# Re-interleaving of the first attention's software pipeline: order of scores, queries, value products and output projection on TensorE, with matching reorders on ScalarE, VectorE and the weight-load queue

A Trainium2 kernel in raw Bass, reviewed for correctness before it was run.

## The reference

~~~python
import numpy as np
import jax
import jax.numpy as jnp
def _softmax(x, axis=-1):
    return jax.nn.softmax(x, axis=axis)
def _gelu(x):
    return jax.nn.gelu(x, approximate=True)
def _silu(x):
    return jax.nn.silu(x)
def _sigmoid(x):
    return jax.nn.sigmoid(x)
def _layernorm(x, axis=-1, eps=1e-05):
    m = jnp.mean(x, axis=axis, keepdims=True)
    v = jnp.var(x, axis=axis, keepdims=True)
    return (x - m) / jnp.sqrt(v + eps)
def _scatter_add(tgt, idx, src, axis=0):
    return tgt.at[idx].add(src)
def _segment_sum(src, seg, n):
    return jax.ops.segment_sum(src, seg, n)
kernel_name = 'mk_decoder_preln_d1_seqx_r8_1fa57f'
def setup_inputs(seed: int=0):
    np.random.seed(seed)
    _w = jnp.asarray
    def _rec_inputs():
        import jax
        import jax.numpy as jnp
        _rk = jax.random.key(seed)
        x = 7.22e-05 + 1 * jax.random.normal(jax.random.fold_in(_rk, 1), (8, 128, 512), jnp.float32)
        _lenS = 128 - jax.random.randint(jax.random.fold_in(_rk, 7), (8,), 0, max(1, 128 // 4) + 1, jnp.int32)
        _lenS2 = 128 - jax.random.randint(jax.random.fold_in(_rk, 8), (8,), 0, max(1, 128 // 4) + 1, jnp.int32)
        _ctx_4096P = jax.random.normal(jax.random.fold_in(_rk, 11), (8, 16, 512), jnp.float32)
        _ctx_4096c = jax.random.dirichlet(jax.random.fold_in(_rk, 511), 0.3 * jnp.ones((16,), jnp.float32), (8, 128))
        _ctx_4096t = jnp.einsum('bsk,bkd->bsd', _ctx_4096c, _ctx_4096P)
        _ctx_4096t = _ctx_4096t * jax.lax.rsqrt(jnp.mean(jnp.square(_ctx_4096t)) + 1e-12) * 0.953939
        ctx_4096 = 4.13588e-05 + 0.999923 * (_ctx_4096t + 0.3 * jax.random.normal(jax.random.fold_in(_rk, 611), (8, 128, 512), jnp.float32))
        _validS = jnp.arange(128)[None, :] < _lenS[:, None]
        _validS2 = jnp.arange(128)[None, :] < _lenS2[:, None]
        _causal = jnp.tril(jnp.ones((128, 128), dtype=bool))
        mask_BxSxS2_bk0 = jnp.logical_not(jnp.broadcast_to(_validS2[:, None, :], (8, 128, 128)))
        return (x, ctx_4096, mask_BxSxS2_bk0)
    x, ctx_4096, mask_BxSxS2_bk0 = _rec_inputs()
    def _L0_attn_setup():
        import jax, jax.numpy as jnp
        import numpy as np
        import math
        DIM, NH, NKV, HD = (512, 32, 8, 128)
        BLOCK, NBLK, TOPK = (32, 128, 16)
        def apply_rope(x, cos, sin):
            b, l, h, d = x.shape
            xr = x.reshape(b, l, h, d // 2, 2)
            xe, xo = (xr[..., 0], xr[..., 1])
            c = cos[None, :, None, :]
            s = sin[None, :, None, :]
            oe = xe * c - xo * s
            oo = xe * s + xo * c
            return jnp.stack([oe, oo], axis=-1).reshape(b, l, h, d)
        key = jax.random.key(seed)
        ks = jax.random.split(key, 8)
        x = jax.random.normal(ks[0], (1, 1, DIM), dtype=jnp.float32)
        start_pos = 512
        inv_freq = 1.0 / 500000.0 ** (np.arange(0, HD, 2, dtype=np.float32) / HD)
        ang = np.float32(start_pos) * inv_freq
        freqs_cos = jnp.asarray(np.cos(ang))[None, :]
        freqs_sin = jnp.asarray(np.sin(ang))[None, :]
        sc = 0.02
        wq = jax.random.normal(ks[1], (NH * HD, DIM), dtype=jnp.float32) * sc
        wk = jax.random.normal(ks[2], (NKV * HD, DIM), dtype=jnp.float32) * sc
        wv = jax.random.normal(ks[3], (NKV * HD, DIM), dtype=jnp.float32) * sc
        wo = jax.random.normal(ks[4], (DIM, NH * HD), dtype=jnp.float32) * sc
        k_cache = jax.random.normal(ks[5], (NBLK, BLOCK, NKV, HD), dtype=jnp.float32)
        v_cache = jax.random.normal(ks[6], (NBLK, BLOCK, NKV, HD), dtype=jnp.float32)
        block_idx = jnp.sort(jax.random.randint(ks[7], (TOPK,), 0, NBLK, dtype=jnp.int32))
        return {'x': x, 'freqs_cos': freqs_cos, 'freqs_sin': freqs_sin, 'wq': wq, 'wk': wk, 'wv': wv, 'wo': wo, 'k_cache': k_cache, 'v_cache': v_cache, 'block_idx': block_idx}
    _L0_attn_all = _L0_attn_setup()
    _L0_attn_in = {k: v for k, v in _L0_attn_all.items() if k in ('freqs_cos', 'freqs_sin', 'wq', 'wk', 'wv', 'wo', 'k_cache', 'v_cache', 'block_idx')}
    del _L0_attn_all
    def _L0_xattn_setup():
        import jax, jax.numpy as jnp
        import numpy as np
        B, LQ, LK, D, H, DH = (2, 128, 128, 512, 32, 128)
        EPS = 1e-05
        def _rmsnorm(x, weight):
            var = jnp.mean(jnp.square(x), axis=-1, keepdims=True)
            return x * jax.lax.rsqrt(var + EPS) * weight
        key = jax.random.key(seed)
        ks = jax.random.split(key, 8)
        scale = 0.02
        return {'hidden_states': jax.random.normal(ks[0], (B, LQ, D), jnp.float32), 'key_value_states': jax.random.normal(ks[1], (B, LK, D), jnp.float32), 'attention_mask': jax.random.randint(ks[2], (B, LQ, LK), 0, 2) > 0, 'position_bias': jax.random.normal(ks[3], (H, LQ, LK), jnp.float32), 'ln_weight': jnp.ones((D,), jnp.float32), 'w_q': jax.random.normal(ks[4], (H * DH, D), jnp.float32) * scale, 'w_k': jax.random.normal(ks[5], (H * DH, D), jnp.float32) * scale, 'w_v': jax.random.normal(ks[6], (H * DH, D), jnp.float32) * scale, 'w_out': jax.random.normal(ks[7], (D, H * DH), jnp.float32) * scale}
    _L0_xattn_all = _L0_xattn_setup()
    _L0_xattn_in = {k: v for k, v in _L0_xattn_all.items() if k in ('position_bias', 'ln_weight', 'w_q', 'w_k', 'w_v', 'w_out')}
    del _L0_xattn_all
    def _L0_ffn_setup():
        import jax, jax.numpy as jnp
        import numpy as np
        D_MODEL = 512
        D_FF = 4 * D_MODEL
        B, S = (2, 256)
        key = jax.random.key(seed)
        kx, k1, kb1, k2, kb2 = jax.random.split(key, 5)
        s1 = 1.0 / np.sqrt(D_MODEL)
        s2 = 1.0 / np.sqrt(D_FF)
        return {'x': jax.random.normal(kx, (B, S, D_MODEL), dtype=jnp.float32), 'W1': jax.random.normal(k1, (D_MODEL, D_FF), dtype=jnp.float32) * s1, 'b1': jax.random.normal(kb1, (D_FF,), dtype=jnp.float32) * 0.01, 'W2': jax.random.normal(k2, (D_FF, D_MODEL), dtype=jnp.float32) * s2, 'b2': jax.random.normal(kb2, (D_MODEL,), dtype=jnp.float32) * 0.01}
    _L0_ffn_all = _L0_ffn_setup()
    _L0_ffn_in = {k: v for k, v in _L0_ffn_all.items() if k in ('W1', 'b1', 'W2', 'b2')}
    del _L0_ffn_all
    return {'x': x, 'ctx_4096': ctx_4096, 'mask_BxSxS2_bk0': mask_BxSxS2_bk0, 'L0_attn_freqs_cos': _L0_attn_in['freqs_cos'], 'L0_attn_freqs_sin': _L0_attn_in['freqs_sin'], 'L0_attn_wq': _L0_attn_in['wq'], 'L0_attn_wk': _L0_attn_in['wk'], 'L0_attn_wv': _L0_attn_in['wv'], 'L0_attn_wo': _L0_attn_in['wo'], 'L0_attn_k_cache': _L0_attn_in['k_cache'], 'L0_attn_v_cache': _L0_attn_in['v_cache'], 'L0_attn_block_idx': _L0_attn_in['block_idx'], 'L0_xattn_position_bias': _L0_xattn_in['position_bias'], 'L0_xattn_ln_weight': _L0_xattn_in['ln_weight'], 'L0_xattn_w_q': _L0_xattn_in['w_q'], 'L0_xattn_w_k': _L0_xattn_in['w_k'], 'L0_xattn_w_v': _L0_xattn_in['w_v'], 'L0_xattn_w_out': _L0_xattn_in['w_out'], 'L0_ffn_W1': _L0_ffn_in['W1'], 'L0_ffn_b1': _L0_ffn_in['b1'], 'L0_ffn_W2': _L0_ffn_in['W2'], 'L0_ffn_b2': _L0_ffn_in['b2']}
def reference(x, ctx_4096, mask_BxSxS2_bk0, L0_attn_freqs_cos, L0_attn_freqs_sin, L0_attn_wq, L0_attn_wk, L0_attn_wv, L0_attn_wo, L0_attn_k_cache, L0_attn_v_cache, L0_attn_block_idx, L0_xattn_position_bias, L0_xattn_ln_weight, L0_xattn_w_q, L0_xattn_w_k, L0_xattn_w_v, L0_xattn_w_out, L0_ffn_W1, L0_ffn_b1, L0_ffn_W2, L0_ffn_b2):
    import jax
    import jax.numpy as jnp
    def _L0_attn_ref(x, freqs_cos, freqs_sin, wq, wk, wv, wo, k_cache, v_cache, block_idx):
        import jax, jax.numpy as jnp
        import numpy as np
        import math
        DIM, NH, NKV, HD = (512, 32, 8, 128)
        BLOCK, NBLK, TOPK = (32, 128, 16)
        def apply_rope(x, cos, sin):
            b, l, h, d = x.shape
            xr = x.reshape(b, l, h, d // 2, 2)
            xe, xo = (xr[..., 0], xr[..., 1])
            c = cos[None, :, None, :]
            s = sin[None, :, None, :]
            oe = xe * c - xo * s
            oo = xe * s + xo * c
            return jnp.stack([oe, oo], axis=-1).reshape(b, l, h, d)
        b, l, _ = x.shape
        n_rep = NH // NKV
        q = (x @ wq.T).reshape(b, l, NH, HD)
        k = (x @ wk.T).reshape(b, l, NKV, HD)
        v = (x @ wv.T).reshape(b, l, NKV, HD)
        q = apply_rope(q, freqs_cos, freqs_sin)
        k = apply_rope(k, freqs_cos, freqs_sin)
        k_sel = k_cache[block_idx].reshape(-1, NKV, HD)
        v_sel = v_cache[block_idx].reshape(-1, NKV, HD)
        k_full = jnp.concatenate([k_sel, k[0]], axis=0)
        v_full = jnp.concatenate([v_sel, v[0]], axis=0)
        k_full = jnp.repeat(k_full.transpose(1, 0, 2)[None], n_rep, axis=1)
        v_full = jnp.repeat(v_full.transpose(1, 0, 2)[None], n_rep, axis=1)
        qh = q.transpose(0, 2, 1, 3)
        scores = jnp.einsum('bhld,bhtd->bhlt', qh, k_full) / math.sqrt(HD)
        attn = jax.nn.softmax(scores, axis=-1)
        out = jnp.einsum('bhlt,bhtd->bhld', attn, v_full)
        out = out.transpose(0, 2, 1, 3).reshape(b, l, NH * HD)
        return out @ wo.T
    def _L0_xattn_ref(hidden_states, key_value_states, attention_mask, position_bias, ln_weight, w_q, w_k, w_v, w_out):
        import jax, jax.numpy as jnp
        import numpy as np
        B, LQ, LK, D, H, DH = (2, 128, 128, 512, 32, 128)
        EPS = 1e-05
        def _rmsnorm(x, weight):
            var = jnp.mean(jnp.square(x), axis=-1, keepdims=True)
            return x * jax.lax.rsqrt(var + EPS) * weight
        x = _rmsnorm(hidden_states, ln_weight)
        b, lq, _ = x.shape
        lk = key_value_states.shape[1]
        h_q = (x @ w_q.T).reshape(b, lq, H, DH)
        h_k = (key_value_states @ w_k.T).reshape(b, lk, H, DH)
        h_v = (key_value_states @ w_v.T).reshape(b, lk, H, DH)
        score = jnp.einsum('bqhd,bkhd->bhqk', h_q, h_k)
        score = score + position_bias[None]
        m = attention_mask[:, None]
        score = jnp.where(m, score, -jnp.inf)
        score = jax.nn.softmax(score, axis=-1)
        score = jnp.where(m, score, 0.0)
        attn = jnp.einsum('bhqk,bkhd->bqhd', score, h_v).reshape(b, lq, H * DH)
        out = attn @ w_out.T
        return hidden_states + out
    def _L0_ffn_ref(x, W1, b1, W2, b2):
        import jax, jax.numpy as jnp
        import numpy as np
        D_MODEL = 512
        D_FF = 4 * D_MODEL
        B, S = (2, 256)
        orig_shape = x.shape
        flat_x = x.reshape(-1, D_MODEL)
        h = jax.nn.gelu(flat_x @ W1 + b1)
        y = h @ W2
        y = jnp.nan_to_num(y, nan=0.0, posinf=0.0, neginf=0.0)
        return y.reshape(orig_shape) + b2
    x = x + _L0_attn_ref(_layernorm(x, axis=-1), L0_attn_freqs_cos, L0_attn_freqs_sin, L0_attn_wq, L0_attn_wk, L0_attn_wv, L0_attn_wo, L0_attn_k_cache, L0_attn_v_cache, L0_attn_block_idx)
    x = x + _L0_xattn_ref(_layernorm(x, axis=-1), ctx_4096, mask_BxSxS2_bk0, L0_xattn_position_bias, L0_xattn_ln_weight, L0_xattn_w_q, L0_xattn_w_k, L0_xattn_w_v, L0_xattn_w_out)
    x = x + _L0_ffn_ref(_layernorm(x, axis=-1), L0_ffn_W1, L0_ffn_b1, L0_ffn_W2, L0_ffn_b2)
    return x
_drawn_inputs = setup_inputs
def setup_inputs(seed=0):
    import zlib
    import numpy as np
    out = dict(_drawn_inputs(seed))
    spreads = {'L0_xattn_ln_weight': (1.0, 0.6)}
    factors = {'L0_attn_freqs_cos': 2.672,
     'L0_attn_freqs_sin': 3.798,
     'L0_attn_wk': 8.0,
     'L0_attn_wv': 5.979,
     'L0_ffn_b1': 36.181,
     'L0_ffn_b2': 25.298,
     'L0_attn_k_cache': 8.0,
     'L0_attn_v_cache': 8.0}
    for name, (base, spread) in spreads.items():
        noise = np.random.default_rng([zlib.crc32(name.encode()), seed]).standard_normal(out[name].shape)
        drawn = base * np.exp(spread * noise) if base else spread * noise
        out[name] = jnp.asarray(drawn.astype(out[name].dtype))
    for name, factor in factors.items():
        out[name] = (out[name] * factor).astype(out[name].dtype)
    return out
~~~

## The kernel before

This version passed the check below.

Parts that the change does not touch are left out, as marked.

~~~python
from contextlib import ExitStack
import concourse.bass as bass
from concourse import mybir
F32 = mybir.dt.float32
F32R = mybir.dt.float32r
U8 = mybir.dt.uint8
I32 = mybir.dt.int32
ALU = mybir.AluOpType
ACT = mybir.ActivationFunctionType
AX_X = mybir.AxisListType.X
P = 128
B, D = 8, 512
C = D // P
TOK = B * P
HALF = TOK // 2
NH, NKV = 32, 8
REP = NH // NKV
TOPK, BLOCK, NBLK = 16, 32, 128
T = TOPK * BLOCK + P
KT = T // P
KB = T // BLOCK
TH = T // 2
FF = 4 * D
NF = FF // P
UNITS = 2 * NH
FUNITS = 2 * NF
SCALE = float(P) ** -0.5
EPS = 1e-5
NEG = -1e30
def decoder_layer(nc, x, ctxT, mask, fcos, fsin, wq, wk, wv, wo, kc, vc, bidx,
                  xbias, lnw, xwq, xwk, xwv, xwo, w1, b1, w2, b2, out):
    with ExitStack() as ctx:
        def sb(stack, name, shape, dt=F32):
            return stack.enter_context(nc.sbuf_tensor(name, shape, dt))
        def pair(stack, name, shape):
            return sb(stack, name + "_hi", shape, F32R), sb(stack, name + "_lo", shape, F32R)
        def sem(name):
            return ctx.enter_context(nc.semaphore(name))
        xacc = sb(ctx, "xacc", [P, B, D])
        xT_hi, xT_lo = pair(ctx, "xT", [P, C, TOK])
        WX = 2 * C * P
# ... lines 42 to 126 left out
        bank = ctx.enter_context(nc.psum_tensor("bank", [P, 8, 512], F32))
# ... lines 128 to 133 left out
        L = {}
# ... lines 135 to 185 left out
        KV_BANK = (4, 5, 4, 6)
        LAST1 = 4 * UNITS
        TURN = 16 * 16
# ... lines 189 to 198 left out
        def _(sp):
# ... lines 200 to 208 left out
            sp.dma_start(kv_raw[:, 1], wk[1]).then_inc(s_kvraw[1], 16)
            sp.dma_start(kv_raw[:, 2], wv[0]).then_inc(s_kvraw[2], 16)
            sp.wait_ge(s_idx_in, 16)
            blks = []
            for t in range(TOPK):
                blk = sp.value_load(idx_sb[0:1, t:t + 1], min_val=0, max_val=NBLK - 1)
                blks.append(blk)
                sp.dma_start(K_all[:, t], kc[bass.ds(blk, 1)].rearrange("a d g t -> (a d) g t"))\
                  .then_inc(s_kcache, 16)
                if t == 1:
                    sp.dma_start(kv_raw[:, 3], wv[1]).then_inc(s_kvraw[3], 16)
                if t == 3:
                    sp.dma_start(wq_raw[:, 1], wq[1]).then_inc(s_wqraw[1], 16)
            for t, blk in enumerate(blks):
                r = BLOCK * (t % (P // BLOCK))
                sp.dma_start(V_all[r:r + BLOCK, t // (P // BLOCK), :],
                             vc[bass.ds(blk, 1)].rearrange("a t n -> (a t) n")).then_inc(s_vcache, 16)
            for h in range(2):
                sp.dma_start(wo_raw[:, h], wo[h]).then_inc(s_woraw[h], 16)
            sp.wait_ge(a["rot"], 1)
            sp.dma_start(wq_raw[:, 0], wq[2]).then_inc(s_wqraw[0], 16)
            def a_turn(n, it, u):
                sp.wait_ge(a["turned"], 4 * n + 4)
                if not isinstance(n, int) or n > 1:
                    sp.wait_ge(a["pv"], n - 1)
                for i in range(4):
                    for j in range(4):
                        sp.dma_start(pT_lo[j * 32:(j + 1) * 32, u % 2, i].bitcast(F32),
                                     probT[i * 32:(i + 1) * 32, u % 2, j]).then_inc(s_pT[u % 2], 16)
            def a_load(it, u):
                if u % 2:
                    return
                h, hp = it * 4 + u // 2, (u // 2) % 2
                if not isinstance(h, int) or h + 3 < NH:
                    sp.wait_ge(a["rot"], h + 2)
                    sp.dma_start(wq_raw[:, (hp + 1) % 2],
                                 wq[bass.ds(h + 3, 1)].rearrange("a p c n -> (a p) c n"))\
                      .then_inc(s_wqraw[(hp + 1) % 2], 16)
                if not isinstance(h, int) or h + 2 < NH:
                    sp.wait_ge(a["wohi"], h + 1)
                    sp.wait_ge(a["wolo"], h + 1)
                    sp.dma_start(wo_raw[:, hp], wo[bass.ds(h + 2, 1)].rearrange("a p n -> (a p) n"))\
                      .then_inc(s_woraw[hp], 16)
            def c_first(n):
                if n == UNITS - 6:
                    sp.wait_ge(a["Vlo"], NH // 2)
                    for ch in range(2):
                        sp.dma_start(c_raw[:, ch, :], ctxT[:, ch, :]).then_inc(s_ctx[ch], 16)
                    sp.wait_ge(a["rot"], NH)
                    sp.dma_start(xwv_raw[:, :, :], xwv[0]).then_inc(s_xvraw, 16)
                if UNITS - 4 <= n < UNITS - 2:
                    ch = n - (UNITS - 6)
                    sp.wait_ge(s_clo, ch - 1)
                    sp.dma_start(c_raw[:, ch % 2, :], ctxT[:, ch, :]).then_inc(s_ctx[ch % 2], 16)
            sp.wait_ge(s_ktr, 2)
            a_turn(0, 0, 0)
            a_load(0, 0)
            for u in range(1, 9):
                a_turn(u, 0, u)
                a_load(0, u)
            with sp.Fori(1, 7) as it:
                for u in range(1, 9):
                    a_turn(it * 8 + u, it, u)
                    a_load(it, u)
            for u in range(1, 8):
                if u == 7:
                    sp.wait_ge(a["S"], LAST1)
                    sp.dma_start(xwk_raw[:, 0], xwk[0]).then_inc(s_xraw["k"][0], 16)
                    sp.dma_start(xwq_raw[:, 0], xwq[0]).then_inc(s_xraw["q"][0], 16)
                a_turn(56 + u, 7, u)
                a_load(7, u)
                c_first(56 + u)
            sp.wait_ge(a["wolo"], NH)
            sp.dma_start(mask_sb[:, :, :], mask).then_inc(s_mask, 16)
            for ch in range(C):
# ... lines 284 to 345 left out
        def _(pool):
# ... lines 347 to 458 left out
            for n in range(FUNITS):
# ... lines 460 to 463 left out
                if 4 <= n < 4 + B:
# ... lines 465 to 467 left out
                    pool.wait_ge(L[3, "xn"], b + 1)
                    g.tensor_tensor(xacc[:, b, :], xacc[:, b, :], b2_sb[:, :], ALU.add).then_inc(s_xb, 1)
        @block.scalar
        def _(act):
            s = nc.scalar
            def copy(dst, src):
                return s.activation(dst, src, ACT.Copy)
            def ln_sqrt(p, cnt):
                tiles = slice(4 * ((cnt - 1) // (2 if p == 2 else 1)), 4 * ((cnt - 1) // (2 if p == 2 else 1)) + 4)
                act.wait_ge(L[p, "stat"], cnt)
                s.activation(nrm[:, 1, tiles], nrm[:, 0, tiles], ACT.Sqrt).then_inc(L[p, "sqrt"], 1)
            def ln_hi(p, half, tiles=None):
                for b in tiles or range(4 * half, 4 * half + 4):
                    act.wait_ge(L[p, "tr"], b + 1)
                    copy(xT_hi[:, :, b * P:(b + 1) * P],
                         bank[:, ln_bank(p, b), :].rearrange("p (c n) -> p c n", c=C)).then_inc(L[p, "hi"], 1)
            def ln_scale(half, tiles):
                act.wait_ge(s_factor, half + 1)
                for b in tiles:
                    s.activation(xn2[:, b, :], xacc[:, b, :], ACT.Identity, bias=nrm[:, 4, b:b + 1],
                                 scale=nrm[:, 6, b:b + 1]).then_inc(L[2, "xn"], 1)
            def second_hi(half, chunks):
                for ch in chunks:
                    act.wait_ge(L[2, "tr"], 4 * half + ch + 1)
                    s.activation(xT_hi[:, ch, half * HALF:(half + 1) * HALF], LN2_bank[half][ch], ACT.Copy,
                                 scale=lnw_sb[:, ch:ch + 1]).then_inc(L[2, "hi"], 1)
            def first_sqrt(cnt, tiles):
                act.wait_ge(L[1, "stat"], cnt)
                s.activation(nrm[:, 1, tiles], nrm[:, 0, tiles], ACT.Sqrt).then_inc(L[1, "sqrt"], 1)
            def kv_evac(m):
                if m < 2:
# ... lines 499 to 506 left out
            def wq_split(h, hp):
                act.wait_ge(a["rot"], h + 1)
                copy(wq_hi[:, hp], wq_rot[:, :, :]).then_inc(a["wqhi"], 1)
            def raw_split(hi, raw, in_sem, loads, out_sem):
                act.wait_ge(in_sem, loads)
                copy(hi, raw).then_inc(out_sem, 1)
            def k_group(grp, slot):
                copy(K_hi[:, slot].rearrange("p (b t) -> p b t", t=BLOCK), K_all[:, :, grp, :]).then_inc(a["Khi"], 1)
            def v_group(grp, slot):
                copy(V_hi[:, slot], V_all[:, :, bass.ds(grp * P, P)] if not isinstance(grp, int)
# ... lines 517 to 524 left out
            def q_evac(n, k, cnt):
                act.wait_ge(a["q"], cnt)
                copy(q_hi[:, k], M_bank).then_inc(a["qhi"], 1)
            first_sqrt(1, slice(0, 1))
            first_sqrt(2, slice(1, 4))
            act.wait_ge(L[1, "tr"], 1)
            copy(x0T[:, :, :], bank[:, ln_bank(1, 0), :].rearrange("p (c n) -> p c n", c=C)).then_inc(s_x0T, 1)
            ln_hi(1, 0, (0,))
            wq_split(0, 0)
# ... lines 534 to 543 left out
            wq_split(1, 1)
            for i in range(2):
                exps(0, 0, i)
            q_evac(1, 1, 2)
            for i in range(2, 4):
                exps(0, 0, i)
            kv_evac(1)
            act.wait_ge(s_kvev, 4)
            act.wait_ge(s_vcache, 16 * TOPK)
            v_group(0, 0)
            raw_split(wo_hi[:, 0], wo_raw[:, 0], s_woraw[0], 16, a["wohi"])
            def out_hi(m):
                act.wait_ge(a["pv"], m + 1)
                copy(by_token(oT_hi[:, :]), by_quarter(O_bank)).then_inc(a["oThi"], 1)
            def a_step(it, u):
                n, k = it * 8 + u, u % 2
                h, hp = it * 4 + u // 2, (u // 2) % 2
                static = isinstance(n, int)
                more1, more2 = (not static or n + 1 < UNITS), (not static or n + 2 < UNITS)
                def prob_hi(j):
                    if static and n == 0:
                        return
                    if j == 0:
                        act.wait_ge(s_pT[(u - 1) % 2], (it * 4 + (u - 1) // 2 + 1) * TURN)
                        if not static or n > 1:
                            act.wait_ge(a["pv"], n - 1)
                    copy(four(pT_hi[:, j, :]), key_tile((u - 1) % 2, j).bitcast(F32)).then_inc(a["pThi"], 1)
                if not static or n > 1:
                    out_hi(n - 2)
                for j in range(4):
                    for t_ in ((0,), (1,), (2, 3), (4,))[j]:
                        prob_hi(t_)
                    if more1:
                        exps(n + 1, u + 1, j)
                    if j == 1 and more2:
                        act.wait_ge(a["q"], n + 3)
                        copy(q_hi[:, k], M_bank).then_inc(a["qhi"], 1)
                    if j == 2 and k == 0:
                        if not static or h + 2 < NH:
                            wq_split(h + 2, hp)
                        if not static or 0 < h < NH:
                            raw_split(wo_hi[:, hp], wo_raw[:, hp], s_woraw[hp], (it * 2 + u // 4 + 1) * 16, a["wohi"])
                if u % 2 == 1 and (not static or n // 4 + 1 < UNITS // 4):
                    pair_ = (it + (u // 4 + 1) // 2, (u // 4 + 1) % 2)
                    last_ = static and n // 4 + 2 == UNITS // 4
                    if u % 4 == 1:
                        k_group(*pair_)
                    if u % 4 == (1 if last_ else 3):
                        v_group(*pair_)
                if static and UNITS - 5 <= n < UNITS - 1:
                    ch = n - (UNITS - 5)
                    act.wait_ge(s_ctx[ch % 2], 16 * (ch // 2 + 1))
                    copy(cT_hi[:, ch, :], c_raw[:, ch % 2, :]).then_inc(s_chi, 1)
            for u in range(9):
                a_step(0, u)
            with act.Fori(1, 7) as it:
                for u in range(1, 9):
                    a_step(it, u)
            for u in range(1, 9):
                a_step(7, u)
                if u == 6:
                    raw_split(xwv_hi[:, :, :], xwv_raw[:, :, :], s_xvraw, 16, c["vwhi"])
            for h_ in range(2):
                raw_split(xwk_hi[:, h_], xwk_raw[:, h_], s_xraw["k"][h_], 16, c["kwhi"])
                raw_split(xwq_hi[:, h_], xwq_raw[:, h_], s_xraw["q"][h_], 16, c["qwhi"])
                if h_ == 0:
                    out_hi(UNITS - 1)
            def k_evac(n, k, cnt):
                act.wait_ge(c["k"], cnt)
                copy(xk[:, k, :, 0, :], XK_bank.rearrange("p (t n) -> p t n", t=4)).then_inc(c["khi"], 1)
            def xq_evac(n, k, cnt):
                act.wait_ge(c["q"], cnt)
                copy(xq_hi[:, k], XQ_bank).then_inc(c["qhi"], 1)
            def c_exps(n, slot):
                for i in range(4):
                    act.wait_ge(c["max"], n + 1)
                    s.activation(xprob[:, slot, i, :], xscore[:, slot, i, :], ACT.Exp,
                                 bias=negmax[:, slot, i:i + 1], scale=1.0,
                                 accum_out=rowsum[:, slot, i:i + 1]).then_inc(c["exp"], 1)
            def residual(tiles):
                for b in tiles:
                    act.wait_ge(L[2, "xn"], b + 1)
# ... lines 626 to 652 left out
            def c_step(it, u):
# ... lines 654 to 657 left out
                act.wait_ge(c["tr"], n + 1)
                copy(xpT[:, :, 0, :], XT_bank.rearrange("p (t n) -> p t n", t=4)).then_inc(c["pThi"], 1)
                vs = (u % 4 == 0 and not (static and n == 0)) or (u % 4 == 3 and more1)
                if vs:
# ... lines 662 to 666 left out
                if more2:
                    act.wait_ge(c["q"], n + 3)
                    copy(xq_hi[:, k], XQ_bank).then_inc(c["qhi"], 1)
                if vs:
                    v_evac(vhalf, 1, cnt + 2)
                act.wait_ge(c["pv"], n + 1)
                copy(xo[:, 0], XO_bank[:, :, 0:P]).then_inc(c["ohi"], 1)
                act.wait_ge(c["osum"], n + 1)
                copy(xoT_hi[:, k].rearrange("p (t n) -> p t n", t=4), xo[:, 1]).then_inc(c["oThi"], 1)
                if more2:
                    k_evac(n + 2, k, n + 3)
# ... lines 678 to 692 left out
            def prob_hi(n):
                act.wait_ge(c["tr"], n + 1)
                copy(xpT[:, :, 0, :], XT_bank.rearrange("p (t n) -> p t n", t=4)).then_inc(c["pThi"], 1)
            def out_hi(n):
                act.wait_ge(c["pv"], n + 1)
# ... lines 698 to 742 left out
        def _(dve):
# ... lines 744 to 760 left out
            def layernorm_first(p, half):
# ... lines 762 to 764 left out
                link(last)
                v.tensor_scalar(nrm[:, 0, sl], meanvar[:, sl, 1], EPS, None, ALU.add).then_inc(L[p, "stat"], 1)
            def layernorm_second(p, xn, half):
                newton(p, half + 1, slice(4 * half, 4 * half + 4), 5)
                for b in range(4 * half, 4 * half + 4):
                    v.tensor_scalar(xn[:, b, :], xacc[:, b, :], meanvar[:, b, 0:1],
                                    nrm[:, 5, b:b + 1], ALU.subtract, ALU.mult).then_inc(L[p, "xn"], 1)
            def ln_lo(p, half, tiles=None):
                for b in tiles or range(4 * half, 4 * half + 4):
                    dve.wait_ge(L[p, "hi"], b + 1)
                    v.tensor_tensor(xT_lo[:, :, b * P:(b + 1) * P],
                                    bank[:, ln_bank(p, b), :].rearrange("p (c n) -> p c n", c=C),
                                    xT_hi[:, :, b * P:(b + 1) * P], ALU.subtract).then_inc(L[p, "lo"], 1)
            dve.wait_ge(s_rope_in, 32)
            v.tensor_copy(rope[:, 0, 64:P], rope[:, 0, 0:64])
            link(v.tensor_copy(rope[:, 1, 64:P], rope[:, 1, 0:64]))
            link(v.tensor_scalar(rope[:, 1, 0:64], rope[:, 1, 0:64], -1.0, None, ALU.mult))
            v.tensor_scalar(ropeq[:, :, :], rope[:, :, :], SCALE, None, ALU.mult).then_inc(s_rope, 1)
            def first_stats(tiles):
                for b in tiles:
                    dve.wait_ge(s_x[b], 16)
                    last = v.bn_stats(stats[:, b, :], xacc[:, b, :])
                return last
            def first_variance(tiles):
                for b in tiles:
                    last = v.bn_aggr(meanvar[:, b, :], stats[:, b, :])
                link(last)
                sl = slice(tiles[0], tiles[-1] + 1)
                v.tensor_scalar(nrm[:, 0, sl], meanvar[:, sl, 1], EPS, None, ALU.add).then_inc(L[1, "stat"], 1)
            def first_norm(cnt, tiles):
                newton(1, cnt, slice(tiles[0], tiles[-1] + 1), 5)
                for b in tiles:
                    v.tensor_scalar(xn1[:, b, :], xacc[:, b, :], meanvar[:, b, 0:1],
                                    nrm[:, 5, b:b + 1], ALU.subtract, ALU.mult).then_inc(L[1, "xn"], 1)
            def k_rope(m):
                dve.wait_ge(s_kvmm, m + 1)
# ... lines 801 to 810 left out
                link(last)
                v.tensor_tensor(knew[:, 2, :], knew[:, 0, :], knew[:, 1, :], ALU.add).then_inc(s_knew, 1)
            def q_lo_evac(k, cnt):
                dve.wait_ge(a["qhi"], cnt)
                v.tensor_tensor(q_lo[:, k], M_bank, q_hi[:, k], ALU.subtract).then_inc(a["qlo"], 1)
            def k_group(grp, slot, cnt):
                dve.wait_ge(a["Khi"], cnt)
                v.tensor_tensor(K_lo[:, slot].rearrange("p (b t) -> p b t", t=BLOCK), K_all[:, :, grp, :],
                                K_hi[:, slot].rearrange("p (b t) -> p b t", t=BLOCK),
                                ALU.subtract).then_inc(a["Klo"], 1)
            def v_group(grp, slot, cnt):
                dve.wait_ge(a["Vhi"], cnt)
                v.tensor_tensor(V_lo[:, slot], V_all[:, :, bass.ds(grp * P, P)] if not isinstance(grp, int)
                                else V_all[:, :, grp * P:(grp + 1) * P],
                                V_hi[:, slot], ALU.subtract).then_inc(a["Vlo"], 1)
            def maxes(n, slot, i):
                dve.wait_ge(a["S"], 4 * n + i + 1)
                v.tensor_reduce(negmax[:, slot, i:i + 1], S_bank[i % 2], mybir.AxisListType.XY, ALU.max,
                                negate=True).then_inc(a["max"], 1)
            def turn(n, it, u, i):
                dve.wait_ge(a["exp"], 4 * n + i + 1)
                if i == 0 and (not isinstance(n, int) or n > 1):
# ... lines 833 to 835 left out
            def out_lo(n):
                dve.wait_ge(a["oThi"], n)
                v.tensor_tensor(by_token(oT_lo[:, :]), by_quarter(O_bank), by_token(oT_hi[:, :]), ALU.subtract)\
                 .then_inc(a["oTlo"], 1)
            def accumulate(sems, m, k, half, i, M, cnt):
                dve.wait_ge(sems["wo"], 4 * m + i + 1)
                v.scalar_tensor_tensor(xacc[:, 4 * half + i, :], M, rinv[:, k, i:i + 1],
                                       xacc[:, 4 * half + i, :], ALU.mult, ALU.add).then_inc(sems["y"], 1)
            link(first_stats((0,)))
            first_variance((0,))
            first_stats((1,))
            first_norm(1, (0,))
            link(first_stats((2, 3)))
            first_variance((1, 2, 3))
            ln_lo(1, 0, (0,))
            first_norm(2, (1, 2, 3))
            first_stats((4, 5))
            ln_lo(1, 0, (1, 2, 3))
            link(first_stats((6, 7)))
            first_variance((4, 5, 6, 7))
            k_rope(0)
            first_norm(3, (4, 5, 6, 7))
            q_lo_evac(0, 1)
            ln_lo(1, 1)
            k_group(0, 0, 1)
            k_rope(1)
            for i in range(2):
                maxes(0, 0, i)
            turn(0, 0, 0, 0)
            q_lo_evac(1, 2)
            maxes(0, 0, 2)
            turn(0, 0, 0, 1)
            maxes(0, 0, 3)
            turn(0, 0, 0, 2)
            v_group(0, 0, 1)
            def a_step(it, u):
                n, k = it * 8 + u, u % 2
                static = isinstance(n, int)
                more1, more2 = (not static or n + 1 < UNITS), (not static or n + 2 < UNITS)
                here, outs = (not static or n < UNITS), (not static or n > 1)
                if here:
                    turn(n, it, u, 3)
                if outs:
                    out_lo(n - 1)
                if here:
                    v.reciprocal(rinv[:, u % 4, :], rowsum[:, u % 4, :]).then_inc(a["rinv"], 1)
                for j in range(4):
                    if more1:
                        maxes(n + 1, 1 - k, j)
                    if j == 1 and more2:
                        dve.wait_ge(a["qhi"], n + 3)
                        v.tensor_tensor(q_lo[:, k], M_bank, q_hi[:, k], ALU.subtract).then_inc(a["qlo"], 1)
                    if outs:
                        if j == 0:
                            dve.wait_ge(a["rinv"], n - 1)
                        accumulate(a, n - 2, (u + 2) % 4, k, j, W_bank[j % 2], None)
                    if more1 and j < 3:
                        turn(n + 1, it, u + 1, j)
                if u % 2 == 1 and (not static or n // 4 + 1 < UNITS // 4):
                    pair_ = (it + (u // 4 + 1) // 2, (u // 4 + 1) % 2, it * 2 + u // 4 + 2)
                    last_ = static and n // 4 + 2 == UNITS // 4
                    if u % 4 == 1:
                        k_group(*pair_)
                    if u % 4 == (1 if last_ else 3):
                        v_group(*pair_)
            for u in range(9):
                a_step(0, u)
            with dve.Fori(1, 7) as it:
                for u in range(1, 9):
                    a_step(it, u)
            for u in range(1, 9):
                a_step(7, u)
            dve.wait_ge(a["rinv"], UNITS)
            dve.wait_ge(a["y"], LAST1 - 4)
            ln_stats(0)
            out_lo(UNITS)
            def last_attention(tiles):
                for i in tiles:
                    accumulate(a, UNITS - 1, 3, 1, i, W_last[i], None)
            def v_evac(half, j, cnt, src=XV_bank):
                dve.wait_ge(c["vhi"], cnt)
                v.tensor_tensor(xV_lo[:, half, 2 * j:2 * j + 2, :], src.rearrange("p (t n) -> p t n", t=2),
                                xV_hi[:, half, 2 * j:2 * j + 2, :], ALU.subtract).then_inc(c["vlo"], 1)
            def xq_lo_evac(k, cnt):
                dve.wait_ge(c["qhi"], cnt)
                v.tensor_tensor(xq_lo[:, k], XQ_bank, xq_hi[:, k], ALU.subtract).then_inc(c["qlo"], 1)
            def xk_lo_evac(k, cnt):
                dve.wait_ge(c["khi"], cnt)
                v.tensor_tensor(xk[:, k, :, 1, :], XK_bank.rearrange("p (t n) -> p t n", t=4), xk[:, k, :, 0, :],
                                ALU.subtract).then_inc(c["klo"], 1)
            def second_variance(half):
                for b in range(4 * half, 4 * half + 4):
                    last = v.bn_aggr(meanvar[:, b, :], stats[:, b, :])
                link(last)
                sl = slice(4 * half, 4 * half + 4)
                v.tensor_scalar(nrm[:, 0, sl], meanvar[:, sl, 1], EPS, None, ALU.add).then_inc(L[2, "stat"], 1)
            def second_inner(half):
                sl = slice(4 * half, 4 * half + 4)
                newton(2, 2 * half + 1, sl, 5)
                link(v.tensor_tensor(nrm[:, 6, sl], nrm[:, 5, sl], nrm[:, 5, sl], ALU.mult))
                link(v.tensor_tensor(nrm[:, 6, sl], nrm[:, 6, sl], meanvar[:, sl, 1], ALU.mult))
                v.tensor_scalar(nrm[:, 0, sl], nrm[:, 6, sl], EPS, None, ALU.add).then_inc(L[2, "stat"], 1)
            def second_outer(half):
                sl = slice(4 * half, 4 * half + 4)
# ... lines 940 to 946 left out
            def second_lo(half):
                for ch in range(C):
                    dve.wait_ge(L[2, "hi"], 4 * half + ch + 1)
                    cols = slice(half * HALF, (half + 1) * HALF)
                    v.scalar_tensor_tensor(xT_lo[:, ch, cols], LN2_bank[half][ch], lnw_sb[:, ch:ch + 1],
                                           xT_hi[:, ch, cols], ALU.mult, ALU.subtract).then_inc(L[2, "lo"], 1)
            second_variance(0)
            v_evac(0, 0, 1, V_first[0])
# ... lines 955 to 968 left out
            for b in (6, 7):
                dve.wait_ge(s_factor, 2)
                v.tensor_scalar(xn2[:, b, :], xacc[:, b, :], meanvar[:, b, 0:1], nrm[:, 6, b:b + 1],
                                ALU.subtract, ALU.mult).then_inc(s_xnv, 1)
            def c_score(n, slot, half):
                dve.wait_ge(c["S"], n + 1)
                dve.wait_ge(c["comb"], n + 1)
                v.tensor_tensor(xscore[:, slot], XS_bank[:, :, 0:P], comb[:, half], ALU.add).then_inc(c_s1, 1)
                dve.wait_ge(c_s1, n + 1)
                v.tensor_tensor(xscore[:, slot], XS_bank[:, :, P:2 * P], xscore[:, slot], ALU.add)\
# ... lines 979 to 990 left out
            for b in range(4, B):
                v.tensor_scalar(xacc[:, b, :], xacc[:, b, :], nrm[:, 8, b:b + 1], nrm[:, 9, b:b + 1],
                                ALU.mult, ALU.add).then_inc(c_res1, 1)
            xq_lo_evac(1, 2)
            def c_step(it, u):
# ... lines 996 to 1003 left out
                v.tensor_tensor(xpT[:, :, 1, :], XT_bank.rearrange("p (t n) -> p t n", t=4), xpT[:, :, 0, :],
                                ALU.subtract).then_inc(c["pTlo"], 1)
                if more1:
                    c_score(n + 1, 1 - k, 1 - k)
# ... lines 1008 to 1012 left out
                if not first:
                    dve.wait_ge(c["rinv"], n)
                acc(0)
                if not static or n > 1:
                    dve.wait_ge(c["y"], 4 * n - 4)
                dve.wait_ge(c["exp"], 4 * n + 4)
                v.reciprocal(rinv[:, k, :], rowsum[:, k, :]).then_inc(c_r1, 1)
                if more2:
                    dve.wait_ge(c["qhi"], n + 3)
                    v.tensor_tensor(xq_lo[:, k], XQ_bank, xq_hi[:, k], ALU.subtract).then_inc(c["qlo"], 1)
                dve.wait_ge(c_r1, n + 1)
                half = unit_of(n)[1] if static else k
                v.tensor_tensor(rinv[:, k, :], rinv[:, k, :], anykey[:, 4 * half:4 * half + 4], ALU.mult)\
                 .then_inc(c["rinv"], 1)
                if vs:
                    v_evac(vhalf, 1, cnt + 2)
# ... lines 1029 to 1136 left out
        def _(pe):
# ... lines 1138 to 1147 left out
            xT = (xT_hi, xT_lo)
            def ln_transpose(p, xn, half, tiles=None):
                for b in tiles or range(4 * half, 4 * half + 4):
                    pe.wait_ge(L[p, "xn"], b + 1)
# ... lines 1152 to 1175 left out
            def k_transpose(m):
# ... lines 1177 to 1181 left out
                last.then_inc(s_ktr, 1)
            def queries(m, h, hp, half, chunks=range(C)):
                pe.wait_ge(a["wqlo"], h + 1)
                cols = slice(half * HALF, (half + 1) * HALF)
# ... lines 1186 to 1200 left out
            def scores(n, k, ks, i):
                cols = slice(i * P, (i + 1) * P)
                K = (K_hi, K_lo)
# ... lines 1204 to 1222 left out
            for i in range(2):
                scores(0, 0, 0, i)
            pe.wait_ge(a["qlo"], 1)
            queries(1, 0, 0, 1)
            for i in range(2, 4):
                pe.wait_ge(a["exp"], i - 1)
                scores(0, 0, 0, i)
            k_transpose(1)
            def a_out(m, hp, i, M):
                last = mm3(M, [z[:, i * P:(i + 1) * P] for z in (oT_hi, oT_lo)],
                           [z[:, hp, :] for z in (wo_hi, wo_lo)], True, True)
                last.then_inc(a["wo"], 1)
            def pv(m, it, u, j):
                if j == 0:
                    if not isinstance(m, int) or m:
                        pe.wait_ge(a["oTlo"], m)
                    if u % 4 == 0:
                        pe.wait_ge(a["Vlo"], it * 2 + u // 4 + 1)
                pe.wait_ge(a["pTlo"], KT * m + j + 1)
                last = mm3(O_bank, [z[:, (u // 4) % 2, j, :] for z in (V_hi, V_lo)],
                           [pT_hi[:, j, :], key_tile(u % 2, j)], j == 0, j == KT - 1)
                if j == KT - 1:
                    last.then_inc(a["pv"], 1)
            def head_out(m, h, hp, i, M):
                if i == 0:
                    pe.wait_ge(a["oTlo"], m + 1)
                    pe.wait_ge(a["wolo"], h + 1)
                if not isinstance(m, int) or 4 * m + i > 1:
                    pe.wait_ge(a["y"], 4 * m + i - 1)
                a_out(m, hp, i, M)
            def a_step(it, u):
                n, k = it * 8 + u, u % 2
                h = it * 4 + u // 2
                static = isinstance(n, int)
                more1, more2 = (not static or n + 1 < UNITS), (not static or n + 2 < UNITS)
                values_, outs = (not static or n > 0), (not static or n > 1)
                for j in range(4):
                    if more1:
                        if j == 0:
                            pe.wait_ge(a["qlo"], n + 2)
                            if u % 4 == 3:
                                pe.wait_ge(a["Klo"], it * 2 + u // 4 + 2)
                        pe.wait_ge(a["exp"], 4 * n + 4 + j - 1)
                        scores(n + 1, 1 - k, ((u + 1) // 4) % 2, j)
                    if more2 and j < 2:
                        queries(n + 2, h + 1, ((u + 2) // 2) % 2, k, (2 * j, 2 * j + 1))
                    if outs:
                        head_out(n - 2, h - 1, ((u - 2) // 2) % 2, j, W_bank[j % 2])
                    if values_:
                        for t_ in ((), (0,), (1, 2), (3, 4))[j]:
                            pv(n - 1, it, u - 1, t_)
            for u in range(9):
                a_step(0, u)
            with pe.Fori(1, 7) as it:
                for u in range(1, 9):
                    a_step(it, u)
            for u in range(1, 7):
                a_step(7, u)
            cT = (cT_hi, cT_lo)
            def values(half, j, cnt, dst=XV_bank):
                if cnt is not None:
                    pe.wait_ge(c["vlo"], cnt)
                for tt in range(2):
                    tok = (4 * half + 2 * j + tt) * P
                    for ch in range(C):
                        last = mm3(dst[:, tt * 2 * P:(tt + 1) * 2 * P], [z[:, ch, tok:tok + P] for z in cT],
                                   [z[:, ch, :] for z in (xwv_hi, xwv_lo)], ch == 0, ch == C - 1)
                last.then_inc(c["v"], 1)
            def first_queries(half):
                pe.wait_ge(c["qwlo"], 1)
                cols = slice(half * HALF, (half + 1) * HALF)
                for ch in range(C):
                    pe.wait_ge(L[2, "lo"], 4 * half + ch + 1)
                    last = mm3(XQ_bank, [z[:, 0, ch, :] for z in (xwq_hi, xwq_lo)], [z[:, ch, cols] for z in xT],
                               ch == 0, ch == C - 1)
                last.then_inc(c["q"], 1)
            def c_queries(h, hp, half):
                pe.wait_ge(c["qwlo"], h + 1)
                project(XQ_bank, [z[:, hp] for z in (xwq_hi, xwq_lo)], xT,
                        slice(half * HALF, (half + 1) * HALF)).then_inc(c["q"], 1)
            def c_keys(h, hp, half):
                pe.wait_ge(c["kwlo"], h + 1)
                project(XK_bank, [z[:, hp] for z in (xwk_hi, xwk_lo)], cT,
                        slice(half * HALF, (half + 1) * HALF)).then_inc(c["k"], 1)
            def c_scores(n, k):
                pe.wait_ge(c["qlo"], n + 1)
                pe.wait_ge(c["klo"], n + 1)
                for i in range(4):
# ... lines 1311 to 1357 left out
            def c_transpose(n, k):
                pe.wait_ge(c["exp"], 4 * n + 4)
                if not isinstance(n, int) or n:
                    pe.wait_ge(c["osum"], min(n, UNITS - 2) if isinstance(n, int) else n)
                for i in range(4):
                    last = t.transpose(XT_bank[:, i * P:(i + 1) * P], xprob[:, k, i, :], ident[:, :])
                last.then_inc(c["tr"], 1)
            def c_step(it, u):
# ... lines 1366 to 1370 left out
                def o(i):
                    if not first:
# ... lines 1373 to 1376 left out
                        if i == 3:
                            pe.wait_ge(c["qlo"], n + 3)
                        elif i or not static or n > 1:
                            pe.wait_ge(c["y"], 4 * n - 4 + i if i else 4 * n - 5)
# ... lines 1381 to 1522 left out
def kernel(**inputs):
# ... lines 1524 to 1528 left out
    for name, a in layouts({k: np.asarray(v) for k, v in inputs.items()}).items():
        a = np.ascontiguousarray(a)
        arrays[f"in_{name}"] = a
        args.append(nc.dram_tensor(f"in_{name}", a.shape, mybir.dt.from_np(a.dtype), kind="ExternalInput").ap())
    out = nc.dram_tensor("out_x", (B, P, D), F32, kind="ExternalOutput").ap()
# ... lines 1534 to 1537 left out
~~~

## The change

The steady-state step of the first attention is reordered so that TensorE always has independent work while the softmax chain of the next unit is in flight. The value products of unit n-1 are spread between the score tiles, and the last two output-projection tiles of unit n-2 move to the end of the step. VectorE picks those two tiles up at the start of the following step, so its maxes and turns for the next unit come earlier. ScalarE converts the probability tiles sooner, and the `wo` load moves to odd units to spread the DMA issue.

~~~diff
--- before.py
+++ after.py
@@ -235,17 +235,15 @@
                     for j in range(4):
                         sp.dma_start(pT_lo[j * 32:(j + 1) * 32, u % 2, i].bitcast(F32),
                                      probT[i * 32:(i + 1) * 32, u % 2, j]).then_inc(s_pT[u % 2], 16)
             def a_load(it, u):
-                if u % 2:
-                    return
                 h, hp = it * 4 + u // 2, (u // 2) % 2
-                if not isinstance(h, int) or h + 3 < NH:
+                if u % 2 == 0 and (not isinstance(h, int) or h + 3 < NH):
                     sp.wait_ge(a["rot"], h + 2)
                     sp.dma_start(wq_raw[:, (hp + 1) % 2],
                                  wq[bass.ds(h + 3, 1)].rearrange("a p c n -> (a p) c n"))\
                       .then_inc(s_wqraw[(hp + 1) % 2], 16)
-                if not isinstance(h, int) or h + 2 < NH:
+                if u % 2 and (not isinstance(h, int) or h + 2 < NH):
                     sp.wait_ge(a["wohi"], h + 1)
                     sp.wait_ge(a["wolo"], h + 1)
                     sp.dma_start(wo_raw[:, hp], wo[bass.ds(h + 2, 1)].rearrange("a p n -> (a p) n"))\
                       .then_inc(s_woraw[hp], 16)
@@ -570,15 +568,15 @@
                     copy(four(pT_hi[:, j, :]), key_tile((u - 1) % 2, j).bitcast(F32)).then_inc(a["pThi"], 1)
                 if not static or n > 1:
                     out_hi(n - 2)
                 for j in range(4):
-                    for t_ in ((0,), (1,), (2, 3), (4,))[j]:
+                    for t_ in ((0, 1), (2,), (3, 4), ())[j]:
                         prob_hi(t_)
+                    if j == 2 and more2:
+                        act.wait_ge(a["q"], n + 3)
+                        copy(q_hi[:, k], M_bank).then_inc(a["qhi"], 1)
                     if more1:
                         exps(n + 1, u + 1, j)
-                    if j == 1 and more2:
-                        act.wait_ge(a["q"], n + 3)
-                        copy(q_hi[:, k], M_bank).then_inc(a["qhi"], 1)
                     if j == 2 and k == 0:
                         if not static or h + 2 < NH:
                             wq_split(h + 2, hp)
                         if not static or 0 < h < NH:
@@ -872,26 +870,40 @@
                 n, k = it * 8 + u, u % 2
                 static = isinstance(n, int)
                 more1, more2 = (not static or n + 1 < UNITS), (not static or n + 2 < UNITS)
                 here, outs = (not static or n < UNITS), (not static or n > 1)
+                late = not static or n > 2
+                def add(m, j):
+                    accumulate(a, n - m, (u + 4 - m) % 4, (u - m) % 2, j, W_bank[j % 2], None)
                 if here:
                     turn(n, it, u, 3)
                 if outs:
                     out_lo(n - 1)
+                if late:
+                    add(3, 2)
+                if more1:
+                    maxes(n + 1, 1 - k, 0)
+                if late:
+                    add(3, 3)
                 if here:
                     v.reciprocal(rinv[:, u % 4, :], rowsum[:, u % 4, :]).then_inc(a["rinv"], 1)
-                for j in range(4):
-                    if more1:
-                        maxes(n + 1, 1 - k, j)
-                    if j == 1 and more2:
-                        dve.wait_ge(a["qhi"], n + 3)
-                        v.tensor_tensor(q_lo[:, k], M_bank, q_hi[:, k], ALU.subtract).then_inc(a["qlo"], 1)
-                    if outs:
-                        if j == 0:
-                            dve.wait_ge(a["rinv"], n - 1)
-                        accumulate(a, n - 2, (u + 2) % 4, k, j, W_bank[j % 2], None)
-                    if more1 and j < 3:
-                        turn(n + 1, it, u + 1, j)
+                if more1:
+                    turn(n + 1, it, u + 1, 0)
+                    maxes(n + 1, 1 - k, 1)
+                if outs:
+                    dve.wait_ge(a["rinv"], n - 1)
+                    add(2, 0)
+                if more1:
+                    turn(n + 1, it, u + 1, 1)
+                    maxes(n + 1, 1 - k, 2)
+                if more2:
+                    dve.wait_ge(a["qhi"], n + 3)
+                    v.tensor_tensor(q_lo[:, k], M_bank, q_hi[:, k], ALU.subtract).then_inc(a["qlo"], 1)
+                if more1:
+                    turn(n + 1, it, u + 1, 2)
+                    maxes(n + 1, 1 - k, 3)
+                if outs:
+                    add(2, 1)
                 if u % 2 == 1 and (not static or n // 4 + 1 < UNITS // 4):
                     pair_ = (it + (u // 4 + 1) // 2, (u // 4 + 1) % 2, it * 2 + u // 4 + 2)
                     last_ = static and n // 4 + 2 == UNITS // 4
                     if u % 4 == 1:
@@ -905,8 +917,10 @@
                     a_step(it, u)
             for u in range(1, 9):
                 a_step(7, u)
             dve.wait_ge(a["rinv"], UNITS)
+            for i in (2, 3):
+                accumulate(a, UNITS - 2, (UNITS - 2) % 4, UNITS % 2, i, W_bank[i % 2], None)
             dve.wait_ge(a["y"], LAST1 - 4)
             ln_stats(0)
             out_lo(UNITS)
             def last_attention(tiles):
@@ -1255,23 +1269,39 @@
                 h = it * 4 + u // 2
                 static = isinstance(n, int)
                 more1, more2 = (not static or n + 1 < UNITS), (not static or n + 2 < UNITS)
                 values_, outs = (not static or n > 0), (not static or n > 1)
-                for j in range(4):
+                def S(j):
                     if more1:
                         if j == 0:
                             pe.wait_ge(a["qlo"], n + 2)
                             if u % 4 == 3:
                                 pe.wait_ge(a["Klo"], it * 2 + u // 4 + 2)
                         pe.wait_ge(a["exp"], 4 * n + 4 + j - 1)
                         scores(n + 1, 1 - k, ((u + 1) // 4) % 2, j)
-                    if more2 and j < 2:
-                        queries(n + 2, h + 1, ((u + 2) // 2) % 2, k, (2 * j, 2 * j + 1))
+                def Q(*chunks):
+                    if more2:
+                        queries(n + 2, h + 1, ((u + 2) // 2) % 2, k, chunks)
+                def O(j):
                     if outs:
                         head_out(n - 2, h - 1, ((u - 2) // 2) % 2, j, W_bank[j % 2])
+                def V(*tiles):
                     if values_:
-                        for t_ in ((), (0,), (1, 2), (3, 4))[j]:
+                        for t_ in tiles:
                             pv(n - 1, it, u - 1, t_)
+                S(0)
+                Q(0, 1)
+                O(0)
+                S(1)
+                V(0)
+                Q(2, 3)
+                S(2)
+                V(1, 2)
+                O(1)
+                S(3)
+                V(3, 4)
+                O(2)
+                O(3)
             for u in range(9):
                 a_step(0, u)
             with pe.Fori(1, 7) as it:
                 for u in range(1, 9):
~~~

## The check

The check is the build for the chip, then a run in the instruction-level simulator with its race detector on. The run must end, and the outputs must be finite and agree with the reference within bounds. The ways it can end:

A. it passes
B. a data race: two accesses to the same memory (SBUF, PSUM or DRAM) that nothing orders, a PSUM bank conflict among them
C. a semaphore race: a wait that different increments can meet, or an increment or clear that is not ordered with a wait and can change what the wait sees
D. deadlock or hang: instructions wait on each other for ever, whether the build finds the cycle, the simulator stops, or the run times out
E. NaN or inf turns up in an output or on the way
F. wrong values: finite, but they differ from the reference by more than the check allows
G. a read of memory that was never written or still holds another tile's data, or an access out of bounds
H. the build refuses the kernel: no space, an operand or instruction that the hardware rules do not allow, or a check of the builder such as low-precision accumulation
I. the chip stops the program with an error

## The review, before the run

Numbering: in step n, TensorE runs scores for n+1, queries for n+2, `pv` for n-1 and `head_out` for n-2.

**oT_hi / oT_lo (least trusted).** Both are single buffers: `copy(by_token(oT_hi[:, :]), by_quarter(O_bank))` has no slot index. `a_out` reads columns `i * P:(i + 1) * P` of both. ScalarE rewrites `oT_hi` in `out_hi(m)`, whose only wait is `act.wait_ge(a["pv"], m + 1)`. That wait protects `O_bank`. It also protects the readers of `oT`, but only if all four `head_out(m-1, ...)` precede the last `pv(m)` in TensorE order.

The old loop had that order: at j = 3, `head_out(n-2, 3)` came before `pv(n-1, 3)` and `pv(n-1, 4)`. The new order ends `S(3)`, `V(3, 4)`, `O(2)`, `O(3)`. So `pv` reaches n while two projections of unit n-2 have still to read `oT`.

First case, n = 2:
- TensorE finishes `V(3, 4)` for unit 1, so `pv` = 2, then starts `O(2)` and `O(3)` for unit 0.
- ScalarE in step 3 runs `out_hi(1)`, which needs only `pv` >= 2, and overwrites `oT_hi`.
- ScalarE's last `exps` before that waits for the max of (3, 3), which follows `S(3)`. `S(3)` also precedes `O(2)`, so it gives no order.
- `O(3)` additionally waits for `y` >= 2, so it may start later still.

The low half has the same hole. VectorE step n runs `out_lo(n - 1)` before `add(3, 2)` and `add(3, 3)`. The waits on `a["wo"]` that would prove the reads of unit n-3 finished therefore come after the overwrite. `turn(n, it, u, 3)` ahead of it waits only for exps, and `oThi` carries only the `pv` order. Nothing else closes the gap in the later steps up to `out_hi(61)`.

The overlap is likely in time as well, since ScalarE tends to be waiting on `pv` when TensorE enters `O(2)`.

**W_bank.** `head_out(m, i)` waits `y` >= 4m+i-1, which releases the bank used two tiles earlier. `O(0)` needs `add(3, 2)` and `O(1)` needs `add(3, 3)`, both early in the same VectorE step. `O(2)` needs `add(2, 0)` and `O(3)` needs `add(2, 1)`. Safe.

**Counts of y.** Units 0 to 61 get two adds in step m+2 and two in step m+3. Unit 62 gets its last two from the added loop after the steps. This gives 63*4 = 252 = `LAST1 - 4`. Safe.

**rinv, rowsum, half.** `(u + 4 - m) % 4` and `(u - m) % 2` select unit n-m. The slot of n-3 is next rewritten in step n+1, behind a turn that waits for the exps of unit n+1, the last of which waits for a max issued after `add(3, 3)` of step n. Safe.

**Deadlock.** `S(1)` needs the exps of unit n, and `S(2)` needs exps(n+1, 0). `Q(2, 3)` follows `V(0)`, which needs `prob_hi(0)`, now issued before any exps of the step. ScalarE's wait `q` >= n+3 is met by `Q(2, 3)` ahead of `S(2)`. `O(3)` needs `add(2, 1)`, which needs `S(3)` and `O(1)`. No cycle found.

**M_bank, q_hi, q_lo.** Queries for n+2 follow the `qlo` >= n+2 wait in `S(0)`. Evacuation is still hi, then lo. Safe.

**O_bank, pT_hi.** `pv` at j = 0 waits `oTlo`, and `prob_hi(0)` waits `pv` >= n-1. Safe.

**wo_hi, wo_raw.** `raw_split` follows exps(n+1, 2), hence `S(2)` of step n, hence the last projections of the older head. The load on odd u covers h = 0 to 29 once each, and the counts on `s_woraw` do not change. Safe.

**Shapes, dtypes, numerics.** Operands and operations are the same; only the order moves. Wrong values could follow from the overwrite, but the race detector should report it first.

A 4%, B 89%, C 1%, D 2%, E 0.5%, F 2.5%, G 0.5%, H 0.3%, I 0.2%

Forecast: B

## The result

The version failed with a data race.

~~~text
RaceCondition: Single-core race (core 0)
WRITE(oT_hi) without proper synchronization with prior op READ(oT_hi) which is PE instruction #282, but this WRITE is only synchronized with PE instructions through #280.
Prior Instruction I-5764 :  PE Matmult out=[dt.float32@bank_set+2048:[[4096, 128], [1, 512]]] in=[dt.float32r@wo_lo_set:[[1024, 128], [1, 512]], dt.float32r@oT_hi_set+256:[[512, 128], [1, 128]]] start_tensor_calc=False stop_tensor_calc=False tile_size=(128, 128) tile_position=(0, 0) 
Current Instruction I-2166 : ACT Activation wait:S[a_pv]>=2 out=[dt.float32r@oT_hi_set:[[512, 128], [32, 4], [128, 4], [1, 32]]] in=[dt.float32@bank_set+3072:[[4096, 128], [1, 512]], 0, 1, 0] func=ActivationFunctionType.Copy  update:S[a_oThi]++1
~~~

## The repair

A later version passed the same check. Against the failing version:

~~~diff
--- before.py
+++ after.py
@@ -870,45 +870,46 @@
                 n, k = it * 8 + u, u % 2
                 static = isinstance(n, int)
                 more1, more2 = (not static or n + 1 < UNITS), (not static or n + 2 < UNITS)
                 here, outs = (not static or n < UNITS), (not static or n > 1)
                 late = not static or n > 2
                 def add(m, j):
                     accumulate(a, n - m, (u + 4 - m) % 4, (u - m) % 2, j, W_bank[j % 2], None)
                 if here:
                     turn(n, it, u, 3)
-                if outs:
-                    out_lo(n - 1)
                 if late:
                     add(3, 2)
                 if more1:
                     maxes(n + 1, 1 - k, 0)
+                if outs:
+                    out_lo(n - 1)
                 if late:
                     add(3, 3)
                 if here:
                     v.reciprocal(rinv[:, u % 4, :], rowsum[:, u % 4, :]).then_inc(a["rinv"], 1)
                 if more1:
                     turn(n + 1, it, u + 1, 0)
                     maxes(n + 1, 1 - k, 1)
                 if outs:
                     dve.wait_ge(a["rinv"], n - 1)
                     add(2, 0)
                 if more1:
                     turn(n + 1, it, u + 1, 1)
                     maxes(n + 1, 1 - k, 2)
                 if more2:
                     dve.wait_ge(a["qhi"], n + 3)
                     v.tensor_tensor(q_lo[:, k], M_bank, q_hi[:, k], ALU.subtract).then_inc(a["qlo"], 1)
                 if more1:
                     turn(n + 1, it, u + 1, 2)
-                    maxes(n + 1, 1 - k, 3)
                 if outs:
                     add(2, 1)
+                if more1:
+                    maxes(n + 1, 1 - k, 3)
                 if u % 2 == 1 and (not static or n // 4 + 1 < UNITS // 4):
                     pair_ = (it + (u // 4 + 1) // 2, (u // 4 + 1) % 2, it * 2 + u // 4 + 2)
                     last_ = static and n // 4 + 2 == UNITS // 4
                     if u % 4 == 1:
                         k_group(*pair_)
                     if u % 4 == (1 if last_ else 3):
                         v_group(*pair_)
             for u in range(9):
                 a_step(0, u)
@@ -1284,29 +1285,30 @@
                 def O(j):
                     if outs:
                         head_out(n - 2, h - 1, ((u - 2) // 2) % 2, j, W_bank[j % 2])
                 def V(*tiles):
                     if values_:
                         for t_ in tiles:
                             pv(n - 1, it, u - 1, t_)
                 S(0)
                 Q(0, 1)
+                S(1)
                 O(0)
-                S(1)
                 V(0)
                 Q(2, 3)
                 S(2)
                 V(1, 2)
                 O(1)
                 S(3)
-                V(3, 4)
+                V(3)
                 O(2)
                 O(3)
+                V(4)
             for u in range(9):
                 a_step(0, u)
             with pe.Fori(1, 7) as it:
                 for u in range(1, 9):
                     a_step(it, u)
             for u in range(1, 7):
                 a_step(7, u)
             cT = (cT_hi, cT_lo)
             def values(half, j, cnt, dst=XV_bank):
~~~

## Which parts matter

Each of these was run through the same check:

- only the part of the repair at lines 879 to 880 (from `if outs:`) of the failing version: deadlocked ("DeadlockException: Deadlock detected! / simulate(): machine quiescent with 8 timeline(s) still parked — deadlock: /   core 0 I-1297: parked on SemWait { wait: SyncWait { sync_type: semaphore, id: 166, ant_name: Some("a_pThi"), wait_mode: sem_ge_imm, wait_value: Some(9), wait_reg: None }, receive_overhead_ns: 35 }")
- only the part of the repair at lines 885 to 885 (from `if late:`) of the failing version: failed with a data race ("RaceCondition: Single-core race (core 0) / WRITE(oT_lo) without proper synchronization with prior op WRITE(oT_lo) which is DVE instruction #98, but this WRITE is only synchronized with DVE instructions through #95. / Prior Instruction I-3751 : DVE TensorTensor wait:S[a_oThi]>=1 out=[dt.float32r@oT_lo_set:[[512, 128], [32, 4], [128, 4], [1, 32]]] in=[dt.float32@bank_set+3072:[[4096, 128], [1, 512]], dt.float32r@oT_hi_set:[[512, 128], [32, 4], [128, 4], [1, 32]]] op=AluOpType.subtract  update:S[a_oTlo]++1")
- only the part of the repair at lines 903 to 906 (from `maxes(n + 1, 1 - k, 3)`) of the failing version: failed with a data race, as before
- only the part of the repair at lines 1293 to 1294 (from `O(0)`) of the failing version: failed with a data race, as before
- only the part of the repair at lines 1301 to 1304 (from `V(3, 4)`) of the failing version: passed the check

## Why

`oT_hi` and `oT_lo` are single buffers: `out_hi` and `out_lo` name no slot. In step n TensorE projects unit n-2 out of them with `O(0)` to `O(3)`. ScalarE refills `oT_hi` in `out_hi(m)`, whose only wait is `act.wait_ge(a["pv"], m + 1)`. For that wait to cover the readers as well as `O_bank`, all four `head_out` calls for unit m-1 must precede the last `pv` of unit m on TensorE.

The earlier loop kept that order, because at j = 3 it ran `head_out` before the value tiles 3 and 4. The changed step ends `S(3)`, `V(3, 4)`, `O(2)`, `O(3)`. `pv` is incremented at j = KT - 1 = 4, inside `V(3, 4)`, so it rises while two projections have still to read.

The message fits by count. In TensorE step 2, `V(3, 4)` ends unit 1 and `pv` becomes 2, then `O(2)` and `O(3)` of unit 0 follow. ScalarE step 3 calls `out_hi(1)`, which waits `pv` >= 2, and the reported write has `S[a_pv]>=2`. The reported read starts at `oT_hi_set+256`. Offsets count elements, so 256 is `i * P` for i = 2, which is `O(2)`. The write is ordered only through TensorE #280, and the read is #282. The message shows the read to be the product of `oT_hi` with `wo_lo`, which neither starts nor stops its group; the body of `mm3` is not printed.

The repair lines that matter are those that split `V(3, 4)` into `V(3)`, `O(2)`, `O(3)`, `V(4)`. Run alone, they passed. They put the increment of `pv` behind every read of unit n-2. The Trainium skill's page "TensorE: Matmul & The Clock Gate" states that matmuls start and complete in program order, so the increment then proves that the reads are done. That is a cure, and the check is not merely silenced. It covers `oT_lo` too: `out_lo` waits on `oThi`, which rises only after `out_hi` has seen `pv`. The failing code left `oT_lo` open in the same way, but the run stopped at `oT_hi` and never reported it.

The other parts do not bear on the reported race:

- Swapping `add(2, 1)` with `maxes(n + 1, 1 - k, 3)`, alone, raced as before.
- Swapping `S(1)` with `O(0)`, alone, raced as before.
- The parts at lines 879 to 880 and at line 885 are one move of `out_lo`, tested as halves, so their failures come from the halving. No run shows the whole move alone.

The insertion alone calls `out_lo` twice. The second write to `oT_lo` is unordered against the first, which waits `S[a_oThi]>=1`, that is `out_lo(1)` in VectorE step 2. This comes before ScalarE step 3, so it says nothing of `oT_hi`.

The removal alone leaves `oTlo` at 0. In TensorE step 2 the order is `S(0)`, `Q(0, 1)`, `O(0)`, `S(1)`, and `O(0)` waits `oTlo` >= 1 for ever. ScalarE has made five `pThi` increments in step 1. In step 2 it makes two at j = 0 and one at j = 1, reaching 8. Next in its order comes `exps(n + 1, u + 1, j)` with j = 1, which depends on `S(1)` through the maxes. The ninth increment, `prob_hi(3)`, lies behind it at j = 2. That matches the parked wait for 9. The issuer of that wait and the body of `exps` are not printed.

The runs do not settle what the other reorders gain in time, nor whether the simulated values were in fact spoiled.

## On a chip

It could do harm: nothing holds ScalarE back from overwriting `oT_hi` while TensorE still reads it for `O(2)` or `O(3)`, which would mix two units in the output projection. This rests on the code and on the Trainium skill's page "Trainium Architecture — The Big Picture", which calls unsynchronised concurrent access to the same memory a real hazard. No chip run is shown.

## The review in hindsight

The review named the fault and chose the right letter. The deciding step was to ask what `act.wait_ge(a["pv"], m + 1)` protects besides `O_bank`: "It also protects the readers of `oT`, but only if all four `head_out(m-1, ...)` precede the last `pv(m)` in TensorE order." It then laid the old order beside the new one and counted the first case: `pv` = 2, `out_hi(1)` in step 3, against `O(2)` of unit 0. The tool reported that pair, with the same wait value and the column offset of `O(2)`.

It also derived the hole in `oT_lo`. No run reported it, but it follows from the printed code.

One small flaw is the remark that `prob_hi(0)` is "now issued before any exps of the step". The earlier version issued it there too, with `(0,)` at j = 0, so that was not new. The deadlock conclusion does not depend on its being new, and the passing run with only the `V`/`O` part of the repair bears it out for that order.

## What to carry to other kernels

When instructions are reordered on one engine, list every buffer that each semaphore increment releases, including those that no line names beside the wait. A read moved behind the increment loses the protection of that wait although no wait and no count has changed. Here a wait meant for a PSUM bank also guarded a single-buffered SBUF operand, and putting the incrementing matmul back behind the last reading matmul, on an engine whose matmuls complete in program order, was enough by itself to pass the check.
